# First-layer residual add moved from the Vector engine to GpSimd, interleaved with the edge-row gathers

A Trainium2 kernel in raw Bass, reviewed for correctness before it was run.

## The reference

~~~python
import numpy as np
import jax
import jax.numpy as jnp
def _softmax(x, axis=-1):
    return jax.nn.softmax(x, axis=axis)
def _gelu(x):
    return jax.nn.gelu(x, approximate=True)
def _silu(x):
    return jax.nn.silu(x)
def _sigmoid(x):
    return jax.nn.sigmoid(x)
def _layernorm(x, axis=-1, eps=1e-05):
    m = jnp.mean(x, axis=axis, keepdims=True)
    v = jnp.var(x, axis=axis, keepdims=True)
    return (x - m) / jnp.sqrt(v + eps)
def _scatter_add(tgt, idx, src, axis=0):
    return tgt.at[idx].add(src)
def _segment_sum(src, seg, n):
    return jax.ops.segment_sum(src, seg, n)
kernel_name = 'mk_gnn_preln_d2_gnn_r64_73597c'
def setup_inputs(seed: int=0):
    np.random.seed(seed)
    _w = jnp.asarray
    def _rec_inputs():
        import jax
        import jax.numpy as jnp
        _gk = jax.random.key(seed)
        x = -0.000202 + 1 * jax.random.normal(jax.random.fold_in(_gk, 1), (100000, 128), jnp.float32)
        src = jax.random.randint(jax.random.fold_in(_gk, 2), (50000,), 0, 100000, jnp.int32)
        dst = jax.random.randint(jax.random.fold_in(_gk, 3), (50000,), 0, 100000, jnp.int32)
        _o = jnp.argsort(dst, stable=True)
        src = src[_o]
        dst = dst[_o]
        edge_type_200 = jax.random.randint(jax.random.fold_in(_gk, 13), (50000,), 0, 200, jnp.int32)
        return (x, src, dst, edge_type_200)
    x, src, dst, edge_type_200 = _rec_inputs()
    def _L0_gnn_setup():
        import jax, jax.numpy as jnp
        import numpy as np
        N = 50000
        E = 500000
        R = 200
        DIN = 128
        DREL = 128
        DOUT = 128
        SLOPE = 0.01
        key = jax.random.key(seed)
        ks = jax.random.split(key, 6)
        x = jax.random.normal(ks[0], (N, DIN), dtype=jnp.float32)
        relation_embedding = jax.random.normal(ks[1], (R, DREL), dtype=jnp.float32)
        edge_index = jax.random.randint(ks[2], (2, E), 0, N, dtype=jnp.int32)
        edge_type = jax.random.randint(ks[3], (E,), 0, R, dtype=jnp.int32)
        W1 = jax.random.normal(ks[4], (2 * DIN + DREL, DOUT), dtype=jnp.float32) * 0.05
        b1 = jnp.zeros((DOUT,), dtype=jnp.float32)
        w2 = jax.random.normal(ks[5], (DOUT,), dtype=jnp.float32) * 0.05
        return {'x': x, 'relation_embedding': relation_embedding, 'W1': W1, 'b1': b1, 'w2': w2, 'edge_index': edge_index, 'edge_type': edge_type}
    _L0_gnn_all = _L0_gnn_setup()
    _L0_gnn_in = {k: v for k, v in _L0_gnn_all.items() if k in ('relation_embedding', 'W1', 'b1', 'w2')}
    del _L0_gnn_all
    def _L1_gnn_setup():
        import jax, jax.numpy as jnp
        import numpy as np
        N_NODES = 100000
        N_EDGES = 25000
        D_FEAT = 128
        key = jax.random.key(seed)
        k1, k2, k3 = jax.random.split(key, 3)
        feats = jax.random.normal(k1, (N_NODES, D_FEAT), dtype=jnp.float32)
        src = jax.random.randint(k2, (N_EDGES,), 0, N_NODES, dtype=jnp.int64)
        dst = jax.random.randint(k3, (N_EDGES,), 0, N_NODES, dtype=jnp.int64)
        return {'feats': feats, 'src': src, 'dst': dst}
    _L1_gnn_all = _L1_gnn_setup()
    _L1_gnn_in = {k: v for k, v in _L1_gnn_all.items() if k in ()}
    del _L1_gnn_all
    return {'x': x, 'src': src, 'dst': dst, 'edge_type_200': edge_type_200, 'L0_gnn_relation_embedding': _L0_gnn_in['relation_embedding'], 'L0_gnn_W1': _L0_gnn_in['W1'], 'L0_gnn_b1': _L0_gnn_in['b1'], 'L0_gnn_w2': _L0_gnn_in['w2']}
def reference(x, src, dst, edge_type_200, L0_gnn_relation_embedding, L0_gnn_W1, L0_gnn_b1, L0_gnn_w2):
    import jax
    import jax.numpy as jnp
    def _L0_gnn_ref(x, relation_embedding, W1, b1, w2, edge_index, edge_type):
        import jax, jax.numpy as jnp
        import numpy as np
        N = 50000
        E = 500000
        R = 200
        DIN = 128
        DREL = 128
        DOUT = 128
        SLOPE = 0.01
        src, dst = (edge_index[0], edge_index[1])
        n = x.shape[0]
        triple = jnp.concatenate([x[src], x[dst], relation_embedding[edge_type]], axis=1)
        c = triple @ W1 + b1
        b = jax.nn.leaky_relu(c @ w2, SLOPE)
        seg_max = jax.ops.segment_max(b, dst, num_segments=n)
        ex = jnp.exp(b - seg_max[dst])
        denom = jax.ops.segment_sum(ex, dst, num_segments=n)
        alpha = ex / denom[dst]
        out = jax.ops.segment_sum(c * alpha[:, None], dst, num_segments=n)
        return jax.nn.leaky_relu(out, SLOPE)
    def _L1_gnn_ref(feats, src, dst):
        import jax, jax.numpy as jnp
        import numpy as np
        N_NODES = 100000
        N_EDGES = 25000
        D_FEAT = 128
        n_nodes = feats.shape[0]
        msgs = feats[src]
        agg = jax.ops.segment_sum(msgs, dst, num_segments=n_nodes)
        deg = jax.ops.segment_sum(jnp.ones_like(dst, dtype=feats.dtype), dst, num_segments=n_nodes)
        out = jnp.where((deg > 0)[:, None], agg, feats)
        return out
    edge_index = jnp.stack([src, dst])
    h = jnp.maximum(_layernorm(x, axis=-1), 0.0)
    x = x + _L0_gnn_ref(h, L0_gnn_relation_embedding, L0_gnn_W1, L0_gnn_b1, L0_gnn_w2, edge_index, edge_type_200)
    h = jnp.maximum(_layernorm(x, axis=-1), 0.0)
    x = x + _L1_gnn_ref(h, src, dst)
    return x
_drawn_inputs = setup_inputs
def setup_inputs(seed=0):
    import zlib
    import numpy as np
    out = dict(_drawn_inputs(seed))
    spreads = {'L0_gnn_b1': (0.0, 0.1)}
    factors = {'L0_gnn_w2': 6.054}
    for name, (base, spread) in spreads.items():
        noise = np.random.default_rng([zlib.crc32(name.encode()), seed]).standard_normal(out[name].shape)
        drawn = base * np.exp(spread * noise) if base else spread * noise
        out[name] = jnp.asarray(drawn.astype(out[name].dtype))
    for name, factor in factors.items():
        out[name] = (out[name] * factor).astype(out[name].dtype)
    return out
~~~

## The kernel before

This version passed the check below.

Parts that the change does not touch are left out, as marked.

~~~python
import concourse.bass as bass
from concourse import mybir
from contextlib import ExitStack
P = 128
D = 128
GS = 16
BG = 4
NBLK = GS // BG
EPS = 1e-5
SLOPE = 0.01
FAR = float(2.0 ** 100)
SKIP = float(2 ** 20)
OFF = 200.0
def wait(engine, semaphore, value):
    if isinstance(value, int) and value <= 0:
        return
    engine.wait_ge(semaphore, value)
class Steps:
    def __init__(self, engine, semaphore, done):
        self.engine, self.semaphore, self.done = engine, semaphore, done
        self.n = 0
    def mark(self, instruction):
# ... lines 23 to 29 left out
def general_path(nc, ctx, sem, buffers, x, src_e, dst_e, typ_e, out):
    f32, i32, u32 = mybir.dt.float32, mybir.dt.int32, mybir.dt.uint32
    ALU, ACT, AX = mybir.AluOpType, mybir.ActivationFunctionType, mybir.AxisListType.X
    ident, w1a, w1s, ub, relw, R, te_p, c_p, y_p, xe, ae, sel, rows, tiny = buffers
    N, T = x.shape[0], dst_e.shape[1] // P
    NP = -(-N // (GS * P)) * GS * P
    C = D + 1
    full, rest = N // P, N % P
    def table(name, n, m):
        return nc.dram_tensor(name, (n, m), f32, kind="Internal").ap()
# ... lines 40 to 90 left out
    NORM = 9
    def tile_of(e, t):
        return e[:, bass.ds(t * P, P)].rearrange("o (p c) -> (o p) c", p=P)
    def rows_of(a, t, n=P):
        return a[bass.ds(t * P, n), :]
    def gather(into, a, at, n, moved):
        nc.gpsimd.indirect_dma_start(out=into, out_offset=None, in_=a,
                                     in_offset=bass.IndirectOffsetOnAxis(ap=at.bitcast(u32), axis=0),
                                     bounds_check=n, oob_is_err=False).then_inc(moved, 16)
    def scatter(a, at, from_, n, moved):
        nc.gpsimd.indirect_dma_start(out=a, out_offset=bass.IndirectOffsetOnAxis(ap=at.bitcast(u32), axis=0), in_=from_,
                                     in_offset=None, bounds_check=n, oob_is_err=False).then_inc(moved, 16)
    with nc.Block() as block:
# ... lines 104 to 128 left out
    with nc.Block() as block:
        walk, inner, moved = sem("g_messages"), sem("g_messages_dve"), sem("g_messages_moved")
        K, KD = 151, 2 * NORM + 8
        roots = Roots("g_messages", 2)
        @block.sync
        def _(sp):
# ... lines 135 to 141 left out
            sp.wait_ge(walk, K * T + 1)
        @block.gpsimd
        def _(pool):
            last_row, last_rel = nc.gpsimd.to_reg(N - 1), nc.gpsimd.to_reg(R - 1)
            with nc.gpsimd.Fori(0, T) as t:
                pool.wait_ge(walk, K * t + 49)
                pool.sem_inc(turned, 1)
                gather(x_src, x, src_i, last_row, moved)
                gather(x_dst, x, dst_i, last_row, moved)
                gather(gathered, relw_d, typ_i, last_rel, moved)
                gather(best0, max_d, dst_i, last_row, moved)
                pool.wait_ge(moved, 80 * t + 64)
                pool.sem_inc(walk, 64)
# ... lines 155 to 199 left out
    with nc.Block() as block:
        walk, inner, moved = sem("g_sums"), sem("g_sums_dve"), sem("g_sums_moved")
        KS, KSD = 86, 5
        @block.sync
        def _(sp):
# ... lines 205 to 209 left out
            sp.wait_ge(walk, KS * T + 1)
        @block.gpsimd
        def _(pool):
            last_row = nc.gpsimd.to_reg(N - 1)
            with nc.gpsimd.Fori(0, T) as t:
                pool.wait_ge(walk, KS * t + 33)
                pool.sem_inc(turned, 1)
                gather(best0, max_d, dst_i, last_row, moved)
                gather(gathered, sum_d, dst_i, last_row, moved)
                pool.wait_ge(moved, 48 * t + 32)
                pool.sem_inc(walk, 32)
# ... lines 221 to 299 left out
    with nc.Block() as block:
        walk, inner, moved = sem("g_agg"), sem("g_agg_dve"), sem("g_agg_moved")
        KG, KGD = 85, NORM + 3
        roots = Roots("g_agg", 1)
        @block.sync
        def _(sp):
# ... lines 306 to 310 left out
            sp.wait_ge(walk, KG * T + 1)
        @block.gpsimd
        def _(pool):
            last_row = nc.gpsimd.to_reg(N - 1)
            with nc.gpsimd.Fori(0, T) as t:
                pool.wait_ge(walk, KG * t + 33)
                pool.sem_inc(turned, 1)
                gather(x_src, mid_d, src_i, last_row, moved)
                gather(gathered, agg_d, dst_i, last_row, moved)
                pool.wait_ge(moved, 48 * t + 32)
                pool.sem_inc(walk, 32)
# ... lines 322 to 353 left out
    def second_layer(chain, roots, t):
        norm_relu(chain, h_src, x_src, roots, t, 0)
        chain.then(v.tensor_scalar(other, gathered[:, D:C], 0.5, None, ALU.is_lt))
        chain.then(v.scalar_tensor_tensor(h_dst, h_src, other, gathered[:, 0:D], ALU.mult, ALU.add))
        chain.then(v.tensor_tensor(x_dst, x_src, h_dst, ALU.add))
    dense("g_second", mid_d, agg_d, out, NORM + 3, Roots("g_second", 1), second_layer)
UN = 3
UE = 2
NODES = UN * P
SLOTS = UE * P
QU = 4
XS = 13
XE = 16
CR = 32
TB = 3
LB = 8
SB_ = 16
AHEAD = 12
LAG = 23
MID = 192.0
FOREIGN = 400.0
# ... lines 375 to 382 left out
def gnn_two_layers(nc, x, src_e, dst_e, typ_e, rel, w1, b1, w2, out):
    f32, bf16, i32, u32 = mybir.dt.float32, mybir.dt.bfloat16, mybir.dt.int32, mybir.dt.uint32
    ALU, ACT, AX = mybir.AluOpType, mybir.ActivationFunctionType, mybir.AxisListType.X
    N = x.shape[0]
    W = dst_e.shape[1]
    EC = W // P
    CH = EC // 4
    R = rel.shape[0]
    RB = R - P
    C = D + 1
    NU = -(-N // NODES)
    NQ = -(-NU // QU)
    TC = 3
    TU = -(-NU // TC)
    assert TU * TC == NU and TU <= P and UN * NU + 1 <= 1024 and EC % 4 == 0
    REST = N - (NU - 1) * NODES
    assert NU - (NQ - 1) * QU == 1 and P < REST < 2 * P
    starts_d = nc.dram_tensor("starts_d", (1024, 1), i32, kind="Internal").ap()
    scan_d = nc.dram_tensor("scan_d", (NU, 4 * SLOTS), f32, kind="Internal").ap()
    place_d = nc.dram_tensor("place_d", (NU, SLOTS), bf16, kind="Internal").ap()
    types_d = nc.dram_tensor("types_d", (NU, SLOTS), bf16, kind="Internal").ap()
    x1_d = nc.dram_tensor("x1_d", (N, D), f32, kind="Internal").ap()
    ctx = ExitStack()
    with ctx:
        def sb(name, shape, dt):
            return ctx.enter_context(nc.sbuf_tensor(name, shape, dt))
        def pb(name, shape, dt):
            return ctx.enter_context(nc.psum_tensor(name, shape, dt))
        def sem(name):
            return ctx.enter_context(nc.semaphore(name))
        ident = sb("ident", [P, P], f32)
        row = sb("row", [P, NODES], f32)
        col = sb("col", [P, 2], f32)
        colp = sb("colp", [P, UN], f32)
        gbase = sb("gbase", [P, TC], f32)
        fold = sb("fold", [P, 32], f32)
# ... lines 419 to 433 left out
        general = sb("general", [P, 1], i32)
        idx_t = sb("idx_t", [P, UE * NU], u32)
        plc_t = sb("plc_t", [P, UE * NU], f32)
        none_t = sb("none_t", [P, UN * NU], f32)
        xn = sb("xn", [P, XS, QU * UN, D], f32)
        xe = sb("xe", [P, XE, UE, D], f32)
        an = sb("an", [P, 3, UN, D], f32)
        ae = sb("ae", [P, 2, UE, D], f32)
        th = sb("th", [P, 2, 2 * SLOTS], f32)
# ... lines 443 to 447 left out
        sel = sb("sel", [P, 2, NODES + 2 * P], f32)
        lr = sb("lr", [P, 2, UN, D + 2], f32)
        scn = sb("scn", [SB_, 2, 4, SLOTS], f32)
        soft = sb("soft", [SB_, 6, SLOTS], f32)
# ... lines 452 to 454 left out
        LC = LB * (UN + UE)
# ... lines 456 to 482 left out
        def part(n, start=None):
            if start is not None:
                taken[0] = start
            at = taken[0]
            taken[0] += n
            assert taken[0] <= XS * QU * UN * D
            return scratch[:, at:at + n]
        with ExitStack() as ctx1:
# ... lines 491 to 513 left out
            NIN = 7
            block = ctx1.enter_context(nc.Block())
            @block.sync
            def _(sp):
# ... lines 518 to 528 left out
                sp.wait_ge(k_startl, 16)
                sp.dma_start(fs[:, :, 0:3], starts_d[0:UN * NU, :].rearrange("(k p j) o -> p k (j o)", p=TU, j=UN),
                             allow_slow_non_contiguous=True).then_inc(k_startl, 16)
                sp.dma_start(fs[:, :, 3:4], starts_d[UN:UN + UN * NU, :].rearrange("(k p j) o -> p k (j o)", p=TU, j=UN)[:, :, 0:1],
                             allow_slow_non_contiguous=True).then_inc(k_startl, 16)
                sp.wait_ge(k_rows, 1)
# ... lines 535 to 538 left out
                sp.wait_ge(k_out, 48)
            @block.gpsimd
            def _(pool):
                g = nc.gpsimd
                steps = Steps(pool, k_pool, 0)
                g.iota(row[:, :], pattern=[[1, NODES]], base=0, channel_multiplier=0, allow_small_or_imprecise_dtypes=True)
                g.iota(row32[:, :], pattern=[[1, 32]], base=0, channel_multiplier=0, allow_small_or_imprecise_dtypes=True)
                g.iota(col[:, :], pattern=[[P, 2]], base=0, channel_multiplier=1, allow_small_or_imprecise_dtypes=True)
                g.iota(colp[:, :], pattern=[[P, UN]], base=-int(MID), channel_multiplier=1, allow_small_or_imprecise_dtypes=True)
                g.iota(gbase[:, :], pattern=[[TU, TC]], base=0, channel_multiplier=1, allow_small_or_imprecise_dtypes=True)
                g.memset(ident[:, :], 0.0)
# ... lines 550 to 610 left out
            def _(dve):
# ... lines 612 to 675 left out
                steps.then(v.tensor_scalar(fo0, pf, float(NODES), None, ALU.is_ge))
                steps.then(v.scalar_tensor_tensor(fo, pf, 0.0, fo0, ALU.is_lt, ALU.add))
                steps.then(v.scalar_tensor_tensor(far, fo, SKIP, pf, ALU.mult, ALU.add))
                steps.then(v.tensor_scalar(pq, far, FOREIGN, None, ALU.min))
# ... lines 680 to 700 left out
        with nc.If(flag == 0), ExitStack() as ctx2:
            class Layer:
                def __init__(self, n):
# ... lines 704 to 715 left out
                    self.y = sem(f"y_{n}")
                    self.own = sem(f"own_{n}")
                    self.x1 = sem(f"x1_{n}")
            L1, L2 = Layer(1), Layer(2)
            x_in = Ring(sem, "x_in", XS, 32)
            stored = Ring(sem, "stored", XS, 32)
            gathered = Ring(sem, "gathered", XE // QU, 16 * UE * QU)
            tables_in = Ring(sem, "tables_in", TB, 32)
            scn_in = Ring(sem, "scn_in", 2, 16)
            s_turn, s_ev, s_selT, s_oh, s_c, s_cs, s_lr = (sem(name) for name in ("turn", "ev", "selT", "oh", "c", "cs", "lr"))
            s_b, s_bT, s_d, s_w, s_sB, s_wT, s_al, s_soft = (sem(name) for name in ("b", "bT", "d", "w", "sB", "wT", "al", "soft"))
            LNB = [(lo, min(lo + LB, NU)) for lo in range(0, NU, LB)]
            SMB = [(lo, min(lo + SB_, NU)) for lo in range(0, NU, SB_)]
            LN_OF = {u: j for j, (lo, hi) in enumerate(LNB) for u in range(lo, hi)}
            SM_OF = {u: k for k, (lo, hi) in enumerate(SMB) for u in range(lo, hi)}
            LN_END = {hi - 1: j for j, (lo, hi) in enumerate(LNB)}
            SM_END = {hi - 1: k for k, (lo, hi) in enumerate(SMB)}
            def column(u, e):
                return (UE * (u // TU) + e) * TU + u % TU
            def xs_of(L, u):
                slot = (L.first_sb + u // QU) % XS
                return xn[:, slot, u % QU * UN:(u % QU + 1) * UN, :]
            def xe_of(L, u):
                return xe[:, (L.first_unit + u) % XE, :, :]
            def valid(u):
                return 0 <= u < NU
            def parts_of(a, q):
                at = q * QU * NODES
                if q < NQ - 1:
                    half = QU * UN // 2
                    return [(a[at + h * half * P:at + (h + 1) * half * P, :].rearrange("(g p) d -> p g d", p=P),
                             h * half, (h + 1) * half, P) for h in range(2)]
                return [(a[at:at + P, :].rearrange("(g p) d -> p g d", p=P), 0, 1, P),
                        (a[at + P:N, :].rearrange("(g p) d -> p g d", p=REST - P), 1, 2, REST - P)]
            block = ctx2.enter_context(nc.Block())
            @block.sync
            def _(sp):
                def load_x(L, a, q):
                    n = L.first_sb + q
                    if n >= XS:
                        sp.wait_ge(stored.of(n - XS), stored.count(n - XS))
                    if L is L2:
                        sp.wait_ge(stored.of(q), stored.count(q))
                    for rows_, g0, g1, np_ in parts_of(a, q):
                        sp.dma_start(xn[0:np_, n % XS, g0:g1, :], rows_).then_inc(x_in.of(n), 16)
                def load_tables(q):
                    wait(sp, s_selT, QU * (q - TB + 1))
                    wait(sp, s_oh, QU * (q - TB + 1))
                    lo, hi = QU * q, min(QU * (q + 1), NU)
                    sp.sem_inc(L1.row_turns, 1)
                    for to, table in ((plr, place_d), (tyr, types_d)):
                        sp.dma_start(to[:, q % TB, 0:(hi - lo) * SLOTS],
                                     table[lo:hi, :].rearrange("g s -> (g s)").partition_broadcast(P)
                                     ).then_inc(tables_in.of(q), 16)
                def load_scan(k):
                    lo, hi = SMB[k]
                    wait(sp, s_al, k - 1)
                    sp.dma_start(scn[0:hi - lo, k % 2, :, :].rearrange("g a b -> g (a b)"), scan_d[lo:hi, :]).then_inc(scn_in.of(k), 16)
                def store(L, a, q):
                    n = L.first_sb + q
                    sp.wait_ge(L.x1, min(QU * (q + 1), NU))
                    for rows_, g0, g1, np_ in parts_of(a, q):
                        sp.dma_start(rows_, xn[0:np_, n % XS, g0:g1, :]).then_inc(stored.of(n), 16)
                for q in range(5):
                    load_x(L1, x, q)
                for q in range(2):
                    load_tables(q)
                load_scan(0)
                load_scan(1)
                behind = 7
                for t in range(NQ + behind):
                    if t + 2 < NQ:
                        load_tables(t + 2)
                    if t + 5 < NQ:
                        load_x(L1, x, t + 5)
                    if t % 4 == 2 and 2 <= t // 4 + 1 < len(SMB):
                        load_scan(t // 4 + 1)
                    if t >= behind:
                        store(L1, x1_d, t - behind)
                for q in range(5):
                    load_x(L2, x1_d, q)
                behind = 1
                for t in range(NQ + behind):
                    if t + 5 < NQ:
                        load_x(L2, x1_d, t + 5)
                    if t >= behind:
                        store(L2, out, t - behind)
                for n in range(2 * NQ - XS, 2 * NQ):
                    sp.wait_ge(stored.of(n), stored.count(n))
            @block.gpsimd
            def _(pool):
                last_row = nc.gpsimd.to_reg(N - 1)
                def gather(L, a, u):
                    if L.first_unit + u >= XE:
                        before = u - XE
                        if before >= 0:
                            pool.wait_ge(L.nrm, before + 1)
                    pool.sem_inc(L.turns, 1)
                    for e in range(UE):
                        j = column(u, e)
                        nc.gpsimd.indirect_dma_start(out=xe_of(L, u)[:, e, :], out_offset=None, in_=a,
                                                     in_offset=bass.IndirectOffsetOnAxis(ap=idx_t[:, j:j + 1], axis=0),
                                                     bounds_check=last_row, oob_is_err=False
                                                     ).then_inc(gathered.of((L.first_unit + u) // QU), 16)
                for u in range(NU):
                    gather(L1, x, u)
                for n in range(NQ - XS, NQ):
                    pool.wait_ge(stored.of(n), stored.count(n))
                pool.wait_ge(L1.nrm, NU)
                for u in range(NU):
                    gather(L2, x1_d, u)
            OWN, EDGE = slice(0, LB * UN), slice(LB * UN, LC)
            def gather_count(L, q):
                n = L.first_sb + q
                units = sum(min(QU, NU - m % NQ * QU) for m in range(n % (XE // QU), n + 1, XE // QU))
                return 16 * UE * units
            @block.vector
            def _(dve):
                v = nc.vector
                def stats(L, u):
                    if not valid(u):
                        return
                    j = LN_OF[u]
                    n = L.first_sb + u // QU
                    if u % QU == 0:
                        dve.wait_ge(x_in.of(n), x_in.count(n))
                        dve.wait_ge(gathered.of(n), gather_count(L, u // QU))
                    at = u - LNB[j][0]
                    for i in range(UN):
                        v.bn_stats(st[:, j % 2, UN * at + i, :], xs_of(L, u)[:, i, :])
                    for e in range(UE):
                        last = v.bn_stats(st[:, j % 2, LB * UN + UE * at + e, :], xe_of(L, u)[:, e, :])
                    if u in LN_END:
                        ln.mark(last)
                def ln_piece(L, s, piece):
                    j = LN_END.get(s + AHEAD - 1) if piece < 3 else LN_END.get(s + AHEAD - 2)
                    if j is None:
                        return
                    msum, dm, m2, dm2, m2e, t0, t1 = (tiny[:, c, :] for c in range(7))
                    s_ = st[:, j % 2, :, :]
                    r = rstd[:, j % 2, :]
                    lo, hi = LNB[j]
                    if piece == 0:
                        ln.settle()
                        v.tensor_tensor(msum, s_[:, :, 1], s_[:, :, 4], ALU.add)
                        v.tensor_tensor(dm, s_[:, :, 1], s_[:, :, 4], ALU.subtract)
                        ln.mark(v.tensor_tensor(m2, s_[:, :, 2], s_[:, :, 5], ALU.add))
                    if piece == 1:
                        ln.settle()
                        v.scalar_tensor_tensor(dm2, dm, 0.25, dm, ALU.mult, ALU.mult)
                        ln.mark(v.tensor_scalar(m2e, m2, 1.0 / D, EPS, ALU.mult, ALU.add))
                    if piece == 2:
                        ln.settle()
                        v.tensor_tensor(var[:, :], dm2, m2e, ALU.add).then_inc(L.var, 1)
                    if piece == 3:
                        dve.wait_ge(L.rstd0, j + 1)
                        ln.mark(v.tensor_tensor(t0, var[:, :], rstd0[:, :], ALU.mult))
                    if piece == 4:
                        ln.settle()
                        ln.mark(v.scalar_tensor_tensor(t1, t0, -0.5, rstd0[:, :], ALU.mult, ALU.mult))
                    if piece == 5:
                        ln.settle()
                        if j >= 2:
                            dve.wait_ge(L.nrm, LNB[j - 2][1])
                        ln.mark(v.scalar_tensor_tensor(r, t1, 1.5, rstd0[:, :], ALU.add, ALU.mult))
                        if L is L2:
                            ln.settle()
                            k = UN * (hi - lo)
                            ln.mark(v.tensor_tensor(r[:, 0:k], r[:, 0:k], none_t[:, UN * lo:UN * hi], ALU.mult))
                    if piece == 6:
                        ln.settle()
                        v.scalar_tensor_tensor(nbias[:, j % 2, :], msum, -0.5, r, ALU.mult, ALU.mult).then_inc(L.rstd, 1)
                mF, mB, d, w, sF, sB = (soft[:, c, :] for c in range(6))
                def softmax_piece(s, piece):
                    after = {0: 1, 1: 2, 2: 3, 3: 4, 4: 5, 5: 6, 6: 7}[piece]
                    k = SM_END.get(s - after)
                    if k is None:
                        return
                    lo, hi = SMB[k]
                    n = hi - lo
                    reset = scn[0:n, k % 2, :, :]
                    if piece == 0:
                        dve.wait_ge(s_cs, hi)
                        wait(dve, s_bT, k)
                        b = cs[:, lo % CR:lo % CR + n, :, D].rearrange("p u e -> p e u")
                        v.scalar_tensor_tensor(sc[:, :, 0:n], b, SLOPE, b, ALU.mult, ALU.max).then_inc(s_b, 1)
                    if piece == 1:
                        dve.wait_ge(scn_in.of(k), scn_in.count(k))
                        dve.wait_ge(s_bT, k + 1)
                        sm.mark(v.tensor_tensor_scan(mF[0:n, :], reset[:, 0, :], s_p[0:n, 0:SLOTS], -FAR, ALU.add, ALU.max))
                    if piece == 2:
                        sm.settle()
                        sm.mark(v.tensor_tensor_scan(mB[0:n, ::-1], reset[:, 1, ::-1], mF[0:n, ::-1], -FAR, ALU.add, ALU.max))
                    if piece == 3:
                        sm.settle()
                        wait(dve, s_w, k)
                        v.tensor_tensor(d[0:n, :], s_p[0:n, 0:SLOTS], mB[0:n, :], ALU.subtract).then_inc(s_d, 1)
                    if piece == 4:
                        dve.wait_ge(s_w, k + 1)
                        sm.mark(v.tensor_tensor_scan(sF[0:n, :], reset[:, 2, :], w[0:n, :], 0.0, ALU.mult, ALU.add))
                    if piece == 5:
                        sm.settle()
                        wait(dve, s_wT, k)
                        v.tensor_tensor_scan(sB[0:n, ::-1], reset[:, 3, ::-1], sF[0:n, ::-1], 0.0, ALU.mult, ALU.max).then_inc(s_sB, 1)
                    if piece == 6:
                        dve.wait_ge(s_wT, k + 1)
                        wT, sT = (s_p[:, 256 + 32 * c:288 + 32 * c].rearrange("p (e u) -> p e u", u=SB_) for c in range(2))
                        sm.then(v.reciprocal(rc[:, :, 0:n], sT[:, :, 0:n]))
                        v.tensor_tensor(alpha[:, k % 2, :, 0:n], wT[:, :, 0:n], rc[:, :, 0:n], ALU.mult).then_inc(s_al, 1)
                def places(u):
                    if not valid(u):
                        return
                    if u % QU == 0:
                        dve.wait_ge(tables_in.of(u // QU), tables_in.count(u // QU))
                    wait(dve, s_turn, u - 1)
                    p = plr[:, u // QU % TB, u % QU * SLOTS:(u % QU + 1) * SLOTS]
                    to = selT[:, u % 2, :]
                    v.tensor_scalar(to[:, 0:P], p[:, 0:P], colp[:, 0:1], None, ALU.is_equal)
                    for i in (1, 2):
                        last = v.tensor_scalar(to[:, P + (i - 1) * SLOTS:P + i * SLOTS], p, colp[:, i:i + 1], None, ALU.is_equal)
                    last.then_inc(s_selT, 1)
                def kinds(u):
                    if not valid(u):
                        return
                    wait(dve, s_c, u - 1)
                    p = tyr[:, u // QU % TB, u % QU * SLOTS:(u % QU + 1) * SLOTS]
                    for i in range(2):
                        last = v.tensor_scalar(ot[:, u % 2, i, :], p, col[:, i:i + 1], None, ALU.is_equal)
                    last.then_inc(s_oh, 1)
                def select(L, u):
                    if not valid(u):
                        return
                    wait(dve, L.y, u - 1)
                    if L is L1:
                        k = SM_OF[u]
                        if u == SMB[k][0]:
                            dve.wait_ge(s_al, k + 1)
                    for e in range(UE):
                        j = column(u, e)
                        to, r = (sel[:, u % 2, 0:NODES], row[:, :]) if e == 0 else (sel[:, u % 2, NODES:], row[:, P:NODES])
                        if L is L1:
                            last = v.tensor_scalar(to, r, plc_t[:, j:j + 1], alpha[:, k % 2, e, u - SMB[k][0]:u - SMB[k][0] + 1],
                                                   ALU.is_equal, ALU.mult)
                        else:
                            last = v.tensor_scalar(to, r, plc_t[:, j:j + 1], None, ALU.is_equal)
                    last.then_inc(L.sel, 1)
                def slope1(u):
                    if not valid(u):
                        return
                    dve.wait_ge(s_lr, u + 1)
                    y = lr[:, u % 2, :, 0:D]
                    v.scalar_tensor_tensor(y, y, SLOPE, y, ALU.mult, ALU.max).then_inc(L1.own, 1)
                def add1(u):
                    if not valid(u):
                        return
                    dve.wait_ge(L1.own, u + 1)
                    v.tensor_scalar(none_t[:, UN * u:UN * (u + 1)], lr[:, u % 2, :, D + 1], 0.5, None, ALU.is_lt)
                    xs = xs_of(L1, u)
                    v.tensor_tensor(xs, xs, lr[:, u % 2, :, 0:D], ALU.add).then_inc(L1.x1, 1)
                def own2(u):
                    if not valid(u):
                        return
                    dve.wait_ge(L2.nrm, u + 1)
                    xs = xs_of(L2, u)
                    v.tensor_tensor(xs, xs, an[:, u % 3, :, :], ALU.add).then_inc(L2.own, 1)
                def add2(u):
                    if not valid(u):
                        return
                    dve.wait_ge(L2.y, u + 1)
                    dve.wait_ge(L2.own, u + 1)
                    xs = xs_of(L2, u)
                    v.tensor_tensor(xs, xs, y_p[:, u % 2, 0:UN * D].rearrange("p (i d) -> p i d", d=D), ALU.add).then_inc(L2.x1, 1)
                ln, sm = Steps(dve, L1.dve, 0), Steps(dve, s_soft, 0)
                for s in range(-AHEAD, NU + LAG + 2):
                    softmax_piece(s, 6)
                    select(L1, s + 1 - LAG)
                    ln_piece(L1, s, 0)
                    ln_piece(L1, s, 3)
                    places(s + 2)
                    ln_piece(L1, s, 1)
                    ln_piece(L1, s, 4)
                    for piece in range(6):
                        softmax_piece(s, piece)
                    slope1(s - LAG - 1)
                    ln_piece(L1, s, 2)
                    ln_piece(L1, s, 5)
                    kinds(s + 1)
                    ln_piece(L1, s, 6)
                    stats(L1, s + AHEAD)
                    add1(s - LAG - 1)
                dve.wait_ge(L1.x1, NU)
                ln = Steps(dve, L2.dve, 0)
                for s in range(-AHEAD, NU + 1):
                    ln_piece(L2, s, 0)
                    ln_piece(L2, s, 3)
                    select(L2, s + 1)
                    ln_piece(L2, s, 1)
                    ln_piece(L2, s, 4)
                    own2(s + 1)
                    ln_piece(L2, s, 2)
                    ln_piece(L2, s, 5)
                    stats(L2, s + AHEAD)
                    ln_piece(L2, s, 6)
                    add2(s - 1)
            @block.scalar
            def _(act):
                a = nc.scalar.activation
                def roots(L, j):
                    act.wait_ge(L.var, j + 1)
                    a(lnv[:, :], var[:, :], ACT.Ln).then_inc(L.ln, 1)
                    act.wait_ge(L.ln, j + 1)
                    a(rstd0[:, :], lnv[:, :], ACT.Exp, scale=-0.5).then_inc(L.rstd0, 1)
                def norm(L, u):
                    if not valid(u):
                        return
                    j = LN_OF[u]
                    if u == LNB[j][0]:
                        act.wait_ge(L.rstd, j + 1)
                    at = u - LNB[j][0]
                    if L is L1:
                        wait(act, s_turn, u - 1)
                    else:
                        wait(act, L2.y, u - 1)
                        wait(act, L2.own, u - 2)
                    own = an[:, u % (2 if L is L1 else 3), :, :]
                    for i in range(UN):
                        c = UN * at + i
                        a(own[:, i, :], xs_of(L, u)[:, i, :], ACT.Relu, bias=nbias[:, j % 2, c:c + 1], scale=rstd[:, j % 2, c:c + 1])
                    for e in range(UE):
                        c = LB * UN + UE * at + e
                        last = a(ae[:, u % 2, e, :], xe_of(L, u)[:, e, :], ACT.Relu, bias=nbias[:, j % 2, c:c + 1],
                                 scale=rstd[:, j % 2, c:c + 1])
                    last.then_inc(L.nrm, 1)
                def turned(u):
                    if not valid(u):
                        return
                    act.wait_ge(s_turn, u + 1)
                    wait(act, s_c, u - 1)
                    a(th[:, u % 2, :], t_p[:, u % 2, :], ACT.Copy).then_inc(s_ev, 1)
                def messages(u):
                    if not valid(u):
                        return
                    act.wait_ge(s_c, u + 1)
                    wait(act, L1.y, u - CR + 1)
                    a(cs[:, u % CR, :, 0:C], c_p[:, u % 2, 0:UE * C].rearrange("p (e c) -> p e c", c=C), ACT.Copy).then_inc(s_cs, 1)
                def slopes(u):
                    if not valid(u):
                        return
                    act.wait_ge(L1.y, u + 1)
                    wait(act, L1.x1, u - 1)
                    a(lr[:, u % 2, :, :].rearrange("p i c -> p (i c)"), y_p[:, u % 2, 0:UN * (D + 2)], ACT.Copy).then_inc(s_lr, 1)
                def exponentials(k):
                    n = SMB[k][1] - SMB[k][0]
                    act.wait_ge(s_d, k + 1)
                    wait(act, s_wT, k)
                    a(soft[0:n, 3, :], soft[0:n, 2, :], ACT.Exp).then_inc(s_w, 1)
                nc.scalar.preload_act_table_set("natural_log_exp_and_others")
                for s in range(-AHEAD, NU + LAG + 1):
                    turned(s + 1)
                    norm(L1, s + 2)
                    messages(s)
                    slopes(s - LAG)
                    if s + AHEAD - 1 in LN_END:
                        roots(L1, LN_END[s + AHEAD - 1])
                    if s - 4 in SM_END:
                        exponentials(SM_END[s - 4])
                for s in range(-AHEAD, NU):
                    norm(L2, s + 2)
                    if s + AHEAD - 1 in LN_END:
                        roots(L2, LN_END[s + AHEAD - 1])
            @block.tensor
            def _(pe):
                mm, tr = nc.tensor.matmul, nc.tensor.transpose
                def turn(u):
                    if not valid(u):
                        return
                    pe.wait_ge(L1.nrm, u + 1)
# ... lines 1093 to 1102 left out
                def messages(u):
                    if not valid(u):
                        return
                    pe.wait_ge(s_ev, u + 1)
# ... lines 1107 to 1118 left out
                def aggregate(L, u):
                    if not valid(u):
                        return
                    pe.wait_ge(L.sel, u + 1)
# ... lines 1123 to 1126 left out
                    else:
                        pe.wait_ge(L.nrm, u + 1)
                        wait(pe, L.x1, u - 1)
                        width = D
                        of = [ae[:, u % 2, e, :] for e in range(UE)]
                    one = sel[:, u % 2, :]
                    for i in range(UN):
                        to = y_p[:, u % 2, i * width:(i + 1) * width]
                        last = mm(to, one[:, i * P:(i + 1) * P], of[0], start=True, stop=i == 0)
# ... lines 1136 to 1145 left out
                def weights_to_columns(k):
# ... lines 1147 to 1153 left out
                    last.then_inc(s_wT, 1)
                for s in range(-AHEAD, NU + LAG + 1):
                    turn(s + 1)
                    messages(s)
                    aggregate(L1, s - LAG)
                    if s - 1 in SM_END:
                        scores_to_rows(SM_END[s - 1])
                    if s - 6 in SM_END:
                        weights_to_columns(SM_END[s - 6])
                for s in range(NU):
                    aggregate(L2, s)
        with nc.Else(), ExitStack() as ctx3:
            general_path(nc, ctx3, sem, general_buffers, x, src_e, dst_e, typ_e, out)
def kernel(x, src, dst, edge_type_200, L0_gnn_relation_embedding, L0_gnn_W1, L0_gnn_b1, L0_gnn_w2):
# ... lines 1168 to 1178 left out
    args = [nc.dram_tensor(f"in_{k}", a.shape, mybir.dt.from_np(a.dtype), kind="ExternalInput").ap() for k, a in arrays.items()]
    out = nc.dram_tensor("out", x.shape, mybir.dt.float32, kind="ExternalOutput").ap()
# ... lines 1181 to 1184 left out
~~~

## The change

The Vector engine carries most of the elementwise work of the first layer, so the residual add `xs + lr` is handed to GpSimd, which otherwise only issues gathers. GpSimd runs `add1` for a unit `behind` iterations after that unit's gather, so the adds trail the pipeline and need not hold up the gathers. The `none_t` flag moves into `slope1`, next to the other reader of `lr`. The semaphores `L1.own` and `L1.x1` keep their meaning and counts.

~~~diff
--- before.py
+++ after.py
@@ -816,10 +816,18 @@
                         nc.gpsimd.indirect_dma_start(out=xe_of(L, u)[:, e, :], out_offset=None, in_=a,
                                                      in_offset=bass.IndirectOffsetOnAxis(ap=idx_t[:, j:j + 1], axis=0),
                                                      bounds_check=last_row, oob_is_err=False
                                                      ).then_inc(gathered.of((L.first_unit + u) // QU), 16)
-                for u in range(NU):
-                    gather(L1, x, u)
+                def add1(u):
+                    pool.wait_ge(L1.own, u + 1)
+                    xs = xs_of(L1, u)
+                    nc.gpsimd.tensor_tensor(xs, xs, lr[:, u % 2, :, 0:D], ALU.add).then_inc(L1.x1, 1)
+                behind = XE + 2 + LAG + 3
+                for u in range(NU + behind):
+                    if u < NU:
+                        gather(L1, x, u)
+                    if u >= behind:
+                        add1(u - behind)
                 for n in range(NQ - XS, NQ):
                     pool.wait_ge(stored.of(n), stored.count(n))
                 pool.wait_ge(L1.nrm, NU)
                 for u in range(NU):
@@ -962,17 +970,11 @@
                 def slope1(u):
                     if not valid(u):
                         return
                     dve.wait_ge(s_lr, u + 1)
+                    v.tensor_scalar(none_t[:, UN * u:UN * (u + 1)], lr[:, u % 2, :, D + 1], 0.5, None, ALU.is_lt)
                     y = lr[:, u % 2, :, 0:D]
                     v.scalar_tensor_tensor(y, y, SLOPE, y, ALU.mult, ALU.max).then_inc(L1.own, 1)
-                def add1(u):
-                    if not valid(u):
-                        return
-                    dve.wait_ge(L1.own, u + 1)
-                    v.tensor_scalar(none_t[:, UN * u:UN * (u + 1)], lr[:, u % 2, :, D + 1], 0.5, None, ALU.is_lt)
-                    xs = xs_of(L1, u)
-                    v.tensor_tensor(xs, xs, lr[:, u % 2, :, 0:D], ALU.add).then_inc(L1.x1, 1)
                 def own2(u):
                     if not valid(u):
                         return
                     dve.wait_ge(L2.nrm, u + 1)
@@ -1001,9 +1003,8 @@
                     ln_piece(L1, s, 5)
                     kinds(s + 1)
                     ln_piece(L1, s, 6)
                     stats(L1, s + AHEAD)
-                    add1(s - LAG - 1)
                 dve.wait_ge(L1.x1, NU)
                 ln = Steps(dve, L2.dve, 0)
                 for s in range(-AHEAD, NU + 1):
                     ln_piece(L2, s, 0)
~~~

## The check

The check is the build for the chip, then a run in the instruction-level simulator with its race detector on. The run must end, and the outputs must be finite and agree with the reference within bounds. The ways it can end:

A. it passes
B. a data race: two accesses to the same memory (SBUF, PSUM or DRAM) that nothing orders, a PSUM bank conflict among them
C. a semaphore race: a wait that different increments can meet, or an increment or clear that is not ordered with a wait and can change what the wait sees
D. deadlock or hang: instructions wait on each other for ever, whether the build finds the cycle, the simulator stops, or the run times out
E. NaN or inf turns up in an output or on the way
F. wrong values: finite, but they differ from the reference by more than the check allows
G. a read of memory that was never written or still holds another tile's data, or an access out of bounds
H. the build refuses the kernel: no space, an operand or instruction that the hardware rules do not allow, or a check of the builder such as low-precision accumulation
I. the chip stops the program with an error

## The review, before the run

Sizes: N = 100000 and NODES = 384 give NU = 261 and NQ = 66. XE = 16, LAG = 23, AHEAD = 12, so `behind = XE + 2 + LAG + 3` = 44.

**Data ordering of the moved add.**
- `lr`: ACT writes it in `slopes`. DVE reads and rewrites it in `slope1` after `s_lr >= u+1`. Pool reads it after `pool.wait_ge(L1.own, u + 1)`. ACT overwrites a slot only after `wait(act, L1.x1, u - 1)`, which matches two slots. Safe.
- `none_t`: it now precedes the instruction that increments `L1.own` on the same engine. It reads column D+1, while the slope writes 0:D. Layer two reads it on DVE much later. Safe.
- `xn`: the unit's stats and norm reads come before its aggregation, hence before `own`. `store` waits on `L1.x1`, and a slot reload waits on `stored`. Safe.
- Counts: one `L1.x1` increment per unit, 261 in all, now from Pool only. `dve.wait_ge(L1.x1, NU)` still matches.
- Operands: both inputs and the output are fp32 in SBUF on the same partitions, with no PSUM operand. GpSimd can do this add. The Trainium skill's SBUF page says two-input DVE work contends with GpSimd reads, which costs time only.
- Numerics: the same fp32 add.

**Progress.** Pool is now both consumer and producer in the ring of waits, and its stream is in order. Iteration u is `gather(L1, x, u)`, then `add1(u - 44)`.

Lower limit on `behind`: `add1(v)` needs `slope1(v)`, which DVE reaches at s = v+24, after `stats(v+35)`. Those stats wait for whole groups of four units, so at most gather v+38. With 44, gathers through v+44 are already issued. Safe on this side.

Upper limit: what must be done before `gather(u)` can proceed?
- It waits `pool.wait_ge(L.nrm, before + 1)` with `before = u - XE`, so norm(u−16) must be done.
- ACT runs `norm(L1, s + 2)` and then `slopes(s - LAG)` in each trip. Norm(u−16) is at s = u−18, after trip u−19, which contains slopes(u−42).
- slopes(u−42) waits `L1.x1 >= u−43`, so add1(u−44) must be complete.
- Pool places add1(u−44) directly after gather(u).

That closes a cycle. With numbers at u = 44:
- Pool has issued gathers 0..43 and no add. `gather(44)` waits `L1.nrm >= 29`.
- ACT at s = 25 has run norm(27), so `L1.nrm` = 28. It then runs `slopes(2)`, which waits `L1.x1 >= 1`.
- `L1.x1` is 0. The only instruction that can raise it first is add1(0), behind gather(44) in Pool's stream.
- norm(28), which would bring `L1.nrm` to 29, is at s = 26, behind slopes(2) in ACT's stream.

Neither wait can be met. DVE and PE cannot help: the change deletes the DVE `add1`, and neither engine raises `L1.nrm`. SP's `store` waits on `L1.x1` too.

The old code put `add1` on DVE, which does not sit behind the gather's ring wait. Here `behind` may be at most 43, so that add1(u−44) is issued in iteration u−1. At 44 it is one iteration too late. Issuing the add before the gather within the iteration would also open the cycle.

The loop is reached when `flag == 0`. About 192 edges per 256-slot unit makes that the expected branch for these inputs. No earlier race shows up, since Pool's adds never start.

The place that deserves the least trust is `behind = XE + 2 + LAG + 3`, together with gather-before-add in Pool's loop.

Chances: A 3%, B 2%, C 0.5%, D 92%, E 0.5%, F 0.5%, G 0.5%, H 0.5%, I 0.5%.

Forecast: D

## The result

The version deadlocked.

~~~text
DeadlockException: Deadlock detected!
simulate(): machine quiescent with 18 timeline(s) still parked — deadlock:
  core 0 I-14582: parked on SemWait { wait: SyncWait { sync_type: semaphore, id: 125, ant_name: Some("x1_1"), wait_mode: sem_ge_imm, wait_value: Some(1), wait_reg: None }, receive_overhead_ns: 8 }
  core 0 I-14584: parked on DeviceAcquire { device: Engine { engine: Activation, component: WAIT_STAGE }, role: OTHER, parts: DeviceParts { mask: 65535, mode: 0 } }
  core 0 I-1803: parked on SemWait { wait: SyncWait { sync_type: semaphore, id: 121, ant_name: Some("nrm_1"), wait_mode: sem_ge_imm, wait_value: Some(29), wait_reg: None }, receive_overhead_ns: 8 }
  core 0 I-21107: parked on SemWait { wait: SyncWait { sync_type: semaphore, id: 121, ant_name: Some("nrm_1"), wait_mode: sem_ge_imm, wait_value: Some(29), wait_reg: None }, receive_overhead_ns: 12 }
  core 0 I-4755: parked on SemWait { wait: SyncWait { sync_type: semaphore, id: 179, ant_name: Some("lr"), wait_mode: sem_ge_imm, wait_value: Some(3), wait_reg: None }, receive_overhead_ns: 7 }
  core 0 I-4756: parked on DeviceAcquire { device: Engine { engine: DVE, component: WAIT_STAGE }, role: OTHER, parts: DeviceParts { mask: 65535, mode: 0 } }
  core 0 I-4758: parked on DeviceAcquire { device: Engine { engine: DVE, component: WAIT_STAGE }, role: OTHER, parts: DeviceParts { mask: 65535, mode: 0 } }
  core 0 I-4759: parked on DeviceAcquire { device: Engine { engine: DVE, component: WAIT_STAGE }, role: OTHER, parts: DeviceParts { mask: 65535, mode: 0 } }
  core 0 I-4760: parked on DeviceAcquire { device: Engine { engine: DVE, component: WAIT_STAGE }, role: OTHER, parts: DeviceParts { mask: 65535, mode: 0 } }
  core 0 I-4761: parked on DeviceAcquire { device: Engine { engine: DVE, component: WAIT_STAGE }, role: OTHER, parts: DeviceParts { mask: 65535, mode: 0 } }
  core 0 I-4762: parked on DeviceAcquire { device: Engine { engine: DVE, component: WAIT_STAGE }, role: OTHER, parts: DeviceParts { mask: 65535, mode: 0 } }
  core 0 I-4763: parked on DeviceAcquire { device: Engine { engine: DVE, component: WAIT_STAGE }, role: OTHER, parts: DeviceParts { mask: 65535, mode: 0 } }
  core 0 I-4764: parked on DeviceAcquire { device: Engine { engine: DVE, component: WAIT_STAGE }, role: OTHER, parts: DeviceParts { mask: 65535, mode: 0 } }
  core 0 I-4770: parked on DeviceAcquire { device: Engine { engine: DVE, component: ISSUE_QUEUE }, role: OTHER, parts: DeviceParts { mask: 65535, mode: 0 } }
  core 0 I-493: parked on SemWait { wait: SyncWa
~~~

## The repair

A later version passed the same check. Against the failing version:

~~~diff
--- before.py
+++ after.py
@@ -815,19 +815,19 @@
                         j = column(u, e)
                         nc.gpsimd.indirect_dma_start(out=xe_of(L, u)[:, e, :], out_offset=None, in_=a,
                                                      in_offset=bass.IndirectOffsetOnAxis(ap=idx_t[:, j:j + 1], axis=0),
                                                      bounds_check=last_row, oob_is_err=False
                                                      ).then_inc(gathered.of((L.first_unit + u) // QU), 16)
                 def add1(u):
                     pool.wait_ge(L1.own, u + 1)
                     xs = xs_of(L1, u)
                     nc.gpsimd.tensor_tensor(xs, xs, lr[:, u % 2, :, 0:D], ALU.add).then_inc(L1.x1, 1)
-                behind = XE + 2 + LAG + 3
+                behind = XE + LAG + 1
                 for u in range(NU + behind):
                     if u < NU:
                         gather(L1, x, u)
                     if u >= behind:
                         add1(u - behind)
                 for n in range(NQ - XS, NQ):
                     pool.wait_ge(stored.of(n), stored.count(n))
                 pool.wait_ge(L1.nrm, NU)
                 for u in range(NU):
~~~

## Why

**The lines.** In GpSimd's loop, `gather(L1, x, u)` comes first in the trip and `add1(u - behind)` second, with `behind = XE + 2 + LAG + 3`, which is 16 + 2 + 23 + 3 = 44. `add1` is now the only instruction that raises `L1.x1`.

**Code order.**
- GpSimd: in trip u = 44 the gather comes before the first add, `add1(0)`. That gather begins with `pool.wait_ge(L.nrm, before + 1)`, and `before = u - XE` = 28, so it waits for 29.
- ScalarE: in trip s = 25 the order is `norm(L1, s + 2)`, which is norm(27), then `slopes(s - LAG)`, which is slopes(2). norm(28) comes in trip s = 26, after slopes(2).

**Who waits for whom.**
- norm(27) brings `L1.nrm` to 28.
- slopes(2) then stops at `wait(act, L1.x1, u - 1)`, which is `L1.x1` >= 1. Only add1(0) can meet that wait, and add1(0) stands behind gather(44).
- gather(44) needs norm(28), which stands behind slopes(2).

The ring is closed with two engines.

**The message.** The printed waits have these counts.
- `x1_1` with `wait_value: Some(1)` is slopes(2).
- `nrm_1` with value 29 appears twice. gather(44) asks for 29, and so does `turn(28)` on TensorE through `pe.wait_ge(L1.nrm, u + 1)`. The text does not say which entry belongs to which engine.
- `lr` with value 3 is slope1(2), through `dve.wait_ge(s_lr, u + 1)`. The VectorE entries parked on `DeviceAcquire` for WAIT_STAGE and ISSUE_QUEUE are consistent with that engine being stopped there.

TensorE and VectorE are victims: neither raises `L1.nrm` or `L1.x1`.

**The general limit.** gather(u) needs norm(u-16). That norm follows slopes(u-42), which needs `L1.x1` >= u-43, so add1(u-44) must be complete. The add that follows gather(u) in its own trip is add1(u-`behind`), so `behind` may be at most 43.

There is also a lower limit. add1(v) needs slope1(v), which VectorE reaches after stats(v+35). stats waits for whole groups of four gathers, so at most for gather v+38. `behind` must therefore be at least 38. The usable range by this count is 38 to 43.

**The repair.** Its only changed line is `behind = XE + LAG + 1`, which is 40. add1(0) then follows gather(40). gather(40) needs `L1.nrm` >= 25, which norm(24) gives in ScalarE's trip s = 22, before slopes(2) in trip s = 25. add1(0) also needs slope1(0), and VectorE's waits before that point reach gather 35 only. When Pool comes to gather(44), the add that slopes(2) needs has already been issued. The cycle is gone, so this is a cure of the dependency and does not merely silence the check. The later version passed.

The move of `none_t` into `slope1`, the operands of the GpSimd add and its `then_inc(L1.x1, 1)` are unchanged by the repair. The fault lies in where the add stands in GpSimd's stream.

**Not settled.** The tool text is cut off, so not all 18 parked timelines are visible. The limits 38 and 43 are arithmetic. Runs are shown only for 44 (fails) and 40 (passes).

## On a chip

It would hang on a chip too: the waits are semaphore waits in in-order instruction streams, and the increment that would meet each one stands behind the other wait in its stream. This rests on the code and on the Trainium skill's page on debugging hangs, which names an unsatisfiable set of semaphore waits as a cause of kernel-level hangs. No chip run is shown.

## The review in hindsight

The review named the right fault and letter. The deciding step was to follow one gather's wait back through ScalarE's order, from norm(u−16) to slopes(u−42) to add1(u−44), and to compare the result with where Pool places that add: "Pool places add1(u−44) directly after gather(u)." The worked trip at u = 44 gave the same values that the tool then printed: 29 for `nrm_1` and 1 for `x1_1`. The stated limit of 43 agrees with the repair's 40.

Two remarks are right but can be made more exact; neither changed the outcome.
- "SP's `store` waits on `L1.x1` too" is true of the code, but SP does not get that far by count. `load_tables(9)` comes before the first store and waits for `s_oh` >= 28. VectorE, stopped at slope1(2) in trip s = 26, has reached only kinds(26), a count of 27.
- "No earlier race shows up, since Pool's adds never start" does not check the adds themselves for races. The bullets on `lr` and `xn` do that, and the passing repair keeps the same add lines under the race detector.

## What to carry to other kernels

When work moves to another engine's in-order stream, that stream's earlier waits become conditions for the moved increment. Follow each such wait back through the other engines' program order and see whether it ends at the increment that now stands behind it. A lag between two tasks in one stream can have both a lower and an upper limit. Here 44 deadlocked and 40 passed, so work out both limits from the ring depths and the order within a trip before choosing the number.
